# A change to a kernel

A Trainium2 kernel in raw Bass. Each change is traced through the code before it is run; then its result is given, and at the end why.

## The inputs

From the reference program:

~~~python
kernel_name = 'mk_conv_attn_hybrid_d2_conv_nchw128_r4_58730a'
~~~

The reference program's inputs, by name, type and shape:

~~~text
x: float32 [8, 32, 16, 16]
L0_conv_w_dw: float32 [16, 1, 5, 5]
L0_conv_ln_w: float32 [16]
L0_conv_w_off: float32 [3, 16]
L0_conv_wq: float32 [32, 32]
L0_conv_wk: float32 [32, 32]
L0_conv_wv: float32 [32, 32]
L0_conv_wo: float32 [32, 32]
L0_conv_rpe: float32 [4, 31, 31]
L1_ffn_gate_w: float32 [16, 32]
L1_ffn_gate_b: float32 [16]
L1_ffn_weight1: float32 [16, 33, 128]
L1_ffn_weight2: float32 [16, 129, 32]
~~~

## The kernel

This version passes the check below. Parts that the changes do not touch are left out, as marked.

~~~python
from contextlib import ExitStack
import numpy as np
import concourse.bass as bass
from concourse import mybir
F32 = mybir.dt.float32
BF16 = mybir.dt.bfloat16
U32 = mybir.dt.uint32
ALU = mybir.AluOpType
ACT = mybir.ActivationFunctionType
AX = mybir.AxisListType
P = 128
B, C = 8, 32
IMG = 16
M = IMG * IMG
NHALF = M // P
G = 2
# ... lines 17 to 19 left out
KS, STRIDE, PAD = 5, 4, 2
# ... lines 21 to 27 left out
NE, HID = 16, 128
E4 = P // C
EQ = NE // E4
TOPK = 8
NT = 2
B4 = B // NT
# ... lines 34 to 41 stand in the diff
SCORE_BOUND = float(C)
TAKEN = -3e38
SQRT_SET, LN_EXP_SET, GELU_SET = 3, 6, 10
SHUT = 2.0 ** 40
# ... lines 46 to 51 left out
CONST_COLS, NCONST = columns(
    ("same_b", B), ("eps", 1), ("bound", 1), ("head", HG), ("ref_x", 1), ("at_row", 4), ("at_pixel", 3),
    ("points", 2 * N),
    ("ident", P), ("center", P), ("avg", P),
    ("same_b4", NT * B), ("minus_b4", B4), ("row_b", B), ("row_slot", E4), ("frac_x", IMG), ("steps", MAXSHIFT),
    ("shut", P), ("center_c", P))
CONST_CUTS = (0, CONST_COLS["ident"][0], CONST_COLS["same_b4"][0], CONST_COLS["shut"][0], NCONST)
# ... lines 59 to 100 left out
def build(nc, x_in, consts_in, weights_in, w1_in, w2_in, out):
    with ExitStack() as ctx:
        def sb(name, shape, dt=F32):
            return ctx.enter_context(nc.sbuf_tensor(name, shape, dt))
        def sem(name):
            return ctx.enter_context(nc.semaphore(name))
        ps = ctx.enter_context(nc.psum_tensor("ps", [P, 8 * 512], F32))
        def bank(n, cols=512):
            return ps[:, 512 * n:512 * n + cols]
# ... lines 110 to 114 left out
        def const(name):
            lo, hi = CONST_COLS[name]
            return cst[:, lo:hi]
# ... lines 118 to 120 left out
        ident, same_b = const("ident"), const("same_b")
# ... lines 122 to 132 left out
        gate_blk = sb("gate_blk", [P, NT, NE, B])
# ... lines 134 to 155 left out
        vo = sb("vo", [P, G, NT, B4 * C])
# ... lines 157 to 179 left out
        d_prob = sb("d_prob", [P, NHALF, 32, N])
        prob_t = sb("prob_t", [P, NHALF, G, NT, P])
        x_nat = sb("x_nat", [P, NT, M])
        wo_sum = sb("wo_sum", [P, G])
# ... lines 184 to 207 stand in the diff
        g_sum = sb("g_sum", [P, 1])
        g_rec = sb("g_rec", [P, 1])
        chosen = sb("chosen", [P, M])
        top = sb("top", [P, TOPK])
        rest = sb("rest", [P, M])
        rec_row = sb("rec_row", [C, P])
        row_rec = sb("row_rec", [P, B])
        picked_t = sb("picked_t", [P, NHALF, P])
        pooled = sb("pooled", [P, EQ, E4, B])
        hidden_blk = sb("hidden_blk", [P, EQ, E4, E4, B])
        out2_blk = sb("out2_blk", [P, B, C])
        y_sb = sb("y_sb", [P, NT, M])
        xnt_ps = bank(0).rearrange("p (h g c) -> p h g c", h=NHALF, g=G)
# ... lines 221 to 243 stand in the diff
        lg_ps = ps[:, 3072:4096].rearrange("p (h g t k j) -> p h g t k j", h=NHALF, g=G, t=NT, k=HG)
        hid_ps = bank(3, P).rearrange("p (q e b) -> p q e b", q=EQ, e=E4)
        first_banks, second_banks = [(2, 3), (4, 5)], (6, 7)
        late_ps = ps[:, 1024:3072].rearrange("p (b h q) -> p b h q", b=B4, h=NHALF)
        def banks(pair, cols):
            return ps[:, 512 * pair[0]:512 * pair[0] + 1024].rearrange("p (b q) -> p b q", b=2)[:, :, 0:cols]
# ... lines 250 to 261 left out
        xn_turned, xn_tok_copied, x_nat_loaded = sem("xn_turned"), sem("xn_tok_copied"), sem("x_nat_loaded")
# ... lines 263 to 274 left out
        vo_done, vo_copied = sem("vo_done"), sem("vo_copied")
# ... lines 276 to 280 left out
        d_exp_ready, d_rec_ready = sem("d_exp_ready"), sem("d_rec_ready")
        d_prob_ready = [sem(f"d_prob_ready{h}") for h in range(NHALF)]
        prob_turned, prob_copied, att_done = sem("prob_turned"), sem("prob_copied"), sem("att_done")
        ln_c_ready, ln_sq_ready, ln_ss_ready, ln_log_ready, ln_rstd_ready = (
# ... lines 285 to 297 stand in the diff
        pooled_done, pooled_ready, hidden_done = sem("pooled_done"), sem("pooled_ready"), sem("hidden_done")
        hidden_ready = sem("hidden_ready")
        out2_done, out2_ready = sem("out2_done"), sem("out2_ready")
        y_done, y_ready = sem("y_done"), sem("y_ready")
        def conv_view(g, i):
            rows = qpad_ps[g][:, STRIDE * i:STRIDE * i + KS, :]
            return bass.AP(tensor=rows.tensor, offset=rows.offset,
                           ap=[list(rows.ap[0]), [STRIDE, NK], [PADIMG, KS], [1, KS]])
# ... lines 306 to 310 left out
        def tap(engine, product, g, window, shift, weights, x0=0):
            return engine.tensor_tensor(
                product[:, g, :, :, x0:], window[:, :, x0 + shift:IMG + shift].rearrange("p (y h) x -> p h y x", h=HG),
                weights[:, g, x0:].unsqueeze(1).unsqueeze(1).to_broadcast([P, HG, IMG, IMG - x0]), ALU.mult)
        def centred_ps(h):
            return att_ps[h].rearrange("p (b c) -> p b c", b=B)
# ... lines 317 to 327 stand in the diff
                cols = slice(CONST_CUTS[n], CONST_CUTS[n + 1])
                sp.dma_start(cst[:, cols], consts_in[:, cols]).then_inc(const_loaded[n], 16)
            sp.dma_start(x_sb[:, 0, :], x_in[0]).then_inc(x_loaded[0], 16)
            load_const(0)
# ... lines 332 to 336 left out
            for t in range(NT):
                for b in range(B4):
                    sp.dma_start(x_nat[C * b:C * b + C, t, :],
                                 x_in[:, GC * (B4 * t + b):GC * (B4 * t + b) + GC, :]).then_inc(x_nat_loaded, 16)
            sp.wait_ge(y_ready, 1)
            sp.dma_start(out[0], y_sb[:, 0, :]).then_inc(stored, 16)
            sp.wait_ge(stored, 32)
        @block.gpsimd
        def _(pool):
            steps = [0]
            def link(ins):
                steps[0] += 1
# ... lines 349 to 354 stand in the diff
            def blocks(dst, src, n_groups, width):
                return nc.gpsimd.tensor_tensor(
                    dst, src.unsqueeze(2).to_broadcast([P, n_groups, B, width]),
                    same_b.unsqueeze(1).unsqueeze(3).to_broadcast([P, n_groups, B, width]), ALU.mult)
# ... lines 359 to 363 left out
            same_b4 = const("same_b4").rearrange("p (t b) -> p t b", t=NT)
            rpe = weight("rpe").rearrange("p (g k) -> p g k", g=G)
            nc.gpsimd.tensor_tensor(
                rpe_blk[:, :, :, :], rpe.unsqueeze(2).to_broadcast([P, G, 4, HG * RPAD]),
                const("minus_b4").unsqueeze(1).unsqueeze(3).to_broadcast([P, G, 4, HG * RPAD]),
                ALU.mult).then_inc(rpe_blk_ready, 1)
            link(nc.gpsimd.tensor_scalar(wk_s[:, :, :], wkvo[:, 0], QK_SCALE, None, ALU.mult))
# ... lines 371 to 374 left out
            nc.gpsimd.tensor_copy(back_to_n[:, :].rearrange("p (r x) -> p x r", x=NK),
                                  ident.rearrange("p (x r) -> p x r", x=NK)).then_inc(back_to_n_ready, 1)
            pool.wait_ge(off_n_ready, 1)
            for g in range(G):
                blocks(woblk[:, g].unsqueeze(1), wkvo[:, 2, g].unsqueeze(1), 1, C).then_inc(wkvo_ready, 1)
            nc.gpsimd.tensor_tensor(
                gate_blk[:, :, :, :], weight("gate_w").unsqueeze(1).unsqueeze(3).to_broadcast([P, NT, NE, B]),
                same_b4.unsqueeze(2).to_broadcast([P, NT, NE, B]), ALU.mult).then_inc(gate_blk_ready, 1)
# ... lines 383 to 388 left out
            nc.gpsimd.tensor_tensor(odd[:, :], odd_over[:, :], over[:, :, 2], ALU.add).then_inc(masks_ready, 1)
# ... lines 390 to 392 left out
            link(nc.gpsimd.tensor_tensor(dist[:, :, :], frac[:, :].unsqueeze(2).to_broadcast([P, G, IMG]),
                                         const("frac_x").unsqueeze(1).to_broadcast([P, G, IMG]), ALU.subtract))
            nc.gpsimd.tensor_scalar(tap_next[:, :, :], dist[:, :, :], 0.0, None, ALU.max)
            link(nc.gpsimd.tensor_scalar(tap_prev[:, :, :], dist[:, :, :], -1.0, 0.0, ALU.mult, ALU.max))
            pool.wait_ge(hat_smp_ready, 1)
            for h in range(NHALF):
                nc.gpsimd.tensor_tensor(w_smp[:, h], hat_smp[:, h], hat_smp[:, 2], ALU.mult).then_inc(w_smp_ready, 1)
            link(nc.gpsimd.tensor_tensor(tap_both[:, :, :], tap_next[:, :, :], tap_prev[:, :, :], ALU.add))
            nc.gpsimd.tensor_scalar(tap_here[:, :, :], tap_both[:, :, :], -1.0, 1.0, ALU.mult,
                                    ALU.add).then_inc(taps_ready, 1)
# ... lines 403 to 405 left out
            tap(nc.gpsimd, right, 0, win, 1, tap_next).then_inc(part_ready[0], 1)
            tap(nc.gpsimd, here, 0, win, 0, tap_here).then_inc(part_ready[0], 1)
            pool.wait_ge(wo_c_ready, 1)
            for g in range(G):
# ... lines 410 to 436 stand in the diff
            act.dma_start(wts[:, 0:WEIGHT_CUT], weights_in[:, 0:WEIGHT_CUT]).then_inc(weights_loaded[0], 16)
            def load_table(functions):
                nc.scalar.add_instruction(mybir.InstLoadActFuncSet(
                    name=nc.get_next_instruction_name(), act_func_set_id=functions, ins=[], outs=[]))
# ... lines 441 to 444 left out
            nc.scalar.activation(gn_std[:, :], meanvar[:, :, 1], ACT.Sqrt, bias=const("eps")).then_inc(gn_std_ready, 1)
            def copy_q(g):
                act.wait_ge(off_ready, g + 1)
                nc.scalar.activation(q_sb[:, g].rearrange("p (y x) -> p y x", y=IMG), q_ps[g],
                                     ACT.Copy).then_inc(q_copied, 1)
            act.wait_ge(xn_turned, 1)
            nc.scalar.activation(xn_tok[:, :, :, :], xnt_ps, ACT.Copy, scale=0.5).then_inc(xn_tok_copied, 1)
            copy_q(0)
            act.wait_ge(centered, 1)
            nc.scalar.activation(off_sq[:, :], cen_ps, ACT.Square).then_inc(squared, 1)
            act.wait_ge(var_done, 1)
            nc.scalar.activation(off_std[:, :], var_ps, ACT.Sqrt, bias=const("eps")).then_inc(off_std_ready, 1)
# ... lines 457 to 465 left out
            def distance(a, k, axis, place):
                act.wait_ge(points_ready, axis + 1)
                return nc.scalar.activation(a[:, k], points[:, axis], ACT.Abs, bias=const(place)[:, k:k + 1],
                                            scale=-1.0)
# ... lines 470 to 474 left out
            nc.scalar.activation(hat_smp[:, :, :], a_smp[:, :, :], ACT.Relu, bias=1.0, scale=-1.0).then_inc(
                hat_smp_ready, 1)
            act.wait_ge(off_done, 4)
            nc.scalar.activation(half_tanh[:, :], off_ps[2], ACT.Tanh, scale=0.5).then_inc(half_tanh_ready, 1)
            load_table(LN_EXP_SET)
            act.wait_ge(shifts_done, 1)
            nc.scalar.activation(win[:, :, :], row_ps[0][:, :, 0:IMG + 1], ACT.Copy).then_inc(win_copied, 1)
            def copy_heads(w, ready):
                for hh in range(HG):
                    nc.scalar.activation(kv[:, w, :, :, hh], kv_ps[w].rearrange("p g (t j) -> p g t j", t=NT), ACT.Copy,
                                         scale=const("head")[:, hh:hh + 1]).then_inc(ready, 1)
# ... lines 486 to 488 left out
            nc.scalar.activation(d_exp[:, 0], d_sub[:, 0], ACT.Exp).then_inc(d_exp_ready, 1)
# ... lines 490 to 492 left out
            nc.scalar.activation(d_exp[:, 1], d_sub[:, 1], ACT.Exp).then_inc(d_exp_ready, 1)
            act.wait_ge(vo_done, 1)
            nc.scalar.activation(vo_c[:, :, :, :], voc_ps, ACT.Copy).then_inc(vo_copied, 1)
            for h in range(NHALF):
                act.wait_ge(prob_turned, h + 1)
# ... lines 498 to 508 stand in the diff
                                     scale=float(C) ** -0.5).then_inc(ln_sq_ready, 1)
            def keep_centred(h):
                nc.scalar.activation(ln_c[:, h], centred_ps(h), ACT.Copy).then_inc(ln_c_ready, 1)
            square_centred(0)
# ... lines 513 to 519 stand in the diff
            keep_centred(1)
            def exponent(dst, scores):
                return nc.scalar.activation(dst, scores, ACT.Exp, bias=const("bound"))
            for h in range(NHALF):
                act.wait_ge(scores_done, h + 1)
                exponent(e_tok[:, 0:2, h], banks(first_banks[h], M)).then_inc(exp_ready, 1)
            act.wait_ge(scores_done, 3)
            exponent(e_tok[:, 2:4].rearrange("p b h q -> p b (h q)"), banks(second_banks, 512)).then_inc(exp_ready, 1)
            act.wait_ge(scores_done, 4)
# ... lines 529 to 554 stand in the diff
            nc.scalar.activation(hidden_diagonal(), hid_ps, ACT.Gelu).then_inc(hidden_ready, 1)
            act.wait_ge(y_done, 2)
            nc.scalar.activation(y_sb[:, 1, :], y_ps[1], ACT.Copy).then_inc(act_step, 1)
            act.wait_ge(act_step, 1)
            act.dma_start(out[1], y_sb[:, 1, :]).then_inc(stored, 16)
        @block.tensor
        def _(pe):
            mm = nc.tensor.matmul
            def nx_rows(nx):
                return slice(nx * P // NK, (nx + 1) * P // NK)
            def keep_busy(wait, n_bank):
                for _ in range(BUSY[wait]):
                    mm(bank(n_bank, P), zeros[:, :], zeros[:, :], start=True, stop=True)
            pe.wait_ge(zeros_set, 1)
            keep_busy("xn_ready", 7)
# ... lines 570 to 584 left out
            mm(cen_ps, const("center"), off[:, :], start=True, stop=True).then_inc(centered, 1)
            pe.wait_ge(squared, 1)
            mm(var_ps, const("avg"), off_sq[:, :], start=True, stop=True).then_inc(var_done, 1)
# ... lines 588 to 662 left out
            pe.wait_ge(x_nat_loaded, 16 * B)
# ... lines 664 to 677 left out
            keep_busy("d_prob_ready", 0)
            for h in range(NHALF):
                pe.wait_ge(d_prob_ready[h], 1)
                for g in range(G):
                    for t in range(NT):
                        first = 2 * B * g + B * t
                        last = nc.tensor.transpose(
                            pt_ps[:, h, g, t], d_prob[:, h, first:first + B].rearrange("p b n -> p (b n)"), ident)
                last.then_inc(prob_turned, 1)
            keep_busy("prob_copied", 7)
            pe.wait_ge(vo_copied, 1)
            for h in range(NHALF):
                pe.wait_ge(prob_copied, h + 1)
                for t in range(NT):
                    for g in range(G):
                        last = mm(att_ps[h][:, P * t:P * t + P], prob_t[:, h, g, t], vo_c[:, g, t],
# ... lines 694 to 705 stand in the diff
                          stop=True, skip_group_check=True)
            def score_first(h):
                for b in range(2):
                    last = score(bank(first_banks[h][b], M), b, h)
                return last
            def score_second(h):
                for b in range(2, 4):
                    last = score(bank(second_banks[b - 2])[:, M * h:M * h + M], b, h, start=(h == 0))
# ... lines 714 to 810 stand in the diff
                          pooled[:, q].rearrange("p e b -> p (e b)"), start=False, stop=True,
                          skip_group_check=True)
# ... lines 813 to 819 stand in the diff
                    last = mm(out2_ps[E4 * B * q:E4 * B * q + E4 * B],
# ... lines 821 to 832 stand in the diff
            def link(ins):
                steps[0] += 1
                ins.then_inc(dve_step, 1)
                dve.wait_ge(dve_step, steps[0])
            tt = nc.vector.tensor_tensor
            ts = nc.vector.tensor_scalar
            stt = nc.vector.scalar_tensor_tensor
            reduce = nc.vector.tensor_reduce
            nc.vector.memset(zeros[:, :], 0.0).then_inc(zeros_set, 1)
            nc.vector.memset(ps[:, 1024:2048], 0.0).then_inc(qpad_zeroed, 1)
            for g in range(G):
                dve.wait_ge(x_loaded[g], 16)
                link(nc.vector.bn_stats(stats[:, g], x_sb[:, g]))
# ... lines 846 to 849 left out
            tt(wblk[:, 0, 0],
               wq[:, 0].rearrange("p (g o) -> p g o", g=G).unsqueeze(2).to_broadcast([P, G, B, GC]),
               same_b.unsqueeze(1).unsqueeze(3).to_broadcast([P, G, B, GC]), ALU.mult).then_inc(wq_ready, 1)
            dve.wait_ge(gn_std_ready, 1)
            link(nc.vector.reciprocal(gn_rstd[:, :], gn_std[:, :]))
            for g in range(G):
                ts(xn[:, g], x_sb[:, g], meanvar[:, g, 0:1], gn_rstd[:, g:g + 1], ALU.subtract,
                   ALU.mult).then_inc(xn_ready, 1)
            dw = weight("dw").rearrange("p (a b) -> p a b", a=KS).unsqueeze(1).to_broadcast([P, NK, KS, KS])
            for g in range(G):
# ... lines 860 to 863 left out
                reduce(off[:, g * N:(g + 1) * N], taps[:, g].rearrange("p i j k -> p (i j) k"), AX.X,
                       ALU.add).then_inc(off_ready, 1)
# ... lines 866 to 871 left out
            tt(off_nblk[:, :, :, :], off_wblk[:, :, :, :], off_rstd[:, :, :].unsqueeze(2).to_broadcast([P, G, B, N]),
               ALU.mult).then_inc(off_n_ready, 1)
            dve.wait_ge(weights_loaded[1], 16)
            link(reduce(wo_sum[:, :], wkvo[:, 2], AX.X, ALU.add))
            stt(out=wo_c[:, :, :], in0=wo_sum[:, :].unsqueeze(2).to_broadcast([P, G, C]), scalar=-1.0 / C,
                in1=wkvo[:, 2], op0=ALU.mult, op1=ALU.add).then_inc(wo_c_ready, 1)
            for axis in range(2):
                dve.wait_ge(tanh_ready, axis + 1)
                stt(out=points[:, axis].rearrange("p (q n) -> p q n", n=N),
                    in0=th[:, axis].rearrange("p (q n) -> p q n", n=N), scalar=OFFSET,
                    in1=const("points")[:, axis * N:(axis + 1) * N].unsqueeze(1).to_broadcast([P, G * B, N]),
                    op0=ALU.mult, op1=ALU.add).then_inc(points_ready, 1)
            for k in range(4):
                dve.wait_ge(a_rel_ready, k + 1)
                ts(minus_hat_rel[:, k], a_rel[:, k], -1.0, 0.0, ALU.add, ALU.min).then_inc(hat_rel_ready, 1)
# ... lines 887 to 900 left out
            stt(out=xs[:, :, :].rearrange("p g n -> p (g n)"), in0=half_tanh[:, :], scalar=1.0,
                in1=xs_ps.rearrange("p g n -> p (g n)"), op0=ALU.add, op1=ALU.mult).then_inc(xs_ready, 1)
# ... lines 903 to 910 left out
            for h in range(NHALF):
                dve.wait_ge(logits_done, h + 1)
                link(reduce(d_max[:, h], lg_rows[h], AX.X, ALU.max))
                tt(d_sub[:, h], lg_rows[h], d_max[:, h].unsqueeze(2).to_broadcast([P, 32, N]),
                   ALU.subtract).then_inc(d_sub_ready, 1)
            for h in range(NHALF):
                dve.wait_ge(d_exp_ready, h + 1)
                link(reduce(d_sum[:, h], d_exp[:, h], AX.X, ALU.add))
                if h == 0:
                    nc.vector.reciprocal(d_rec[:, h], d_sum[:, h]).then_inc(d_rec_ready, 1)
                else:
                    link(nc.vector.reciprocal(d_rec[:, h], d_sum[:, h]))
                    by_denominator(nc.vector, h).then_inc(d_prob_ready[h], 1)
            def by_token(a):
                return a.unsqueeze(2).to_broadcast([P, B, C])
# ... lines 926 to 932 stand in the diff
                tt(t1[:, h], centred_ps(h) if h else ln_c[:, h], by_token(ln_rstd[:, 0, h]),
# ... lines 934 to 964 stand in the diff
                tt(g_tok[:, h], raw_ps[:, h], ln_rstd[:, 1, h].unsqueeze(1).to_broadcast([P, NE, B]),
                   ALU.mult).then_inc(g_tok_ready, 1)
            dve.wait_ge(g_done, 1)
            link(nc.vector.max(top[:, :], g_ps[0]))
            ts(g_low[:, :], top[:, 0:1], -1.0, None, ALU.mult).then_inc(g_low_ready, 1)
            nc.vector.match_replace(rest[:, :], top[:, :], g_ps[0], TAKEN).then_inc(g_low_ready, 1)
            dve.wait_ge(g_low_ready, 2)
            dve.wait_ge(g_exp_ready, 1)
            for h in range(NHALF):
                tokens = slice(P * h, P * h + P)
                stt(out=chosen[:, tokens], in0=rest[:, tokens], scalar=0.5 * TAKEN, in1=g_exp[:, tokens],
                    op0=ALU.is_le, op1=ALU.mult).then_inc(chosen_ready, 1)
                if h == 0:
# ... lines 978 to 989 stand in the diff
                tt(pooled[C * e:C * e + C, :, e, :],
# ... lines 991 to 1003 stand in the diff
    from concourse.bass_utils import run_bass_kernel_spmd
    x_rows = np.ascontiguousarray(np.asarray(x).reshape(B, G, GC, M).transpose(1, 0, 2, 3).reshape(G, P, M))
    w = np.zeros((P, NWEIGHT), np.float32)
# ... lines 1007 to 1038 left out
~~~

## The check

Each version is built for the chip and then run in the instruction-level simulator with its race detector on. The run must end, and the outputs must be finite and agree with the reference within bounds. A version can fail by a data race, a semaphore race, a deadlock, NaN or inf, wrong values, a read of memory that it has not written, or a refusal by the build. The simulator fills memory that was never written with NaN and refuses most reads of bytes that still belong to an earlier tile.

## Change 1, to the kernel above

~~~diff
--- before.py
+++ after.py
@@ -34,8 +34,8 @@
 EPS = 1e-5
 BUSY = {
     "xn_ready": 45, "off_ready": 22, "off_blk_ready": 28, "w_smp_ready": 20, "xs_ready": 8,
-    "d_prob_ready": 0, "prob_copied": 3, "t1_ready": 20, "t1_copied": 7, "g_tok_ready": 8,
-    "chosen_ready": 14, "hidden_ready": 3, "out2_ready": 2,
+    "d_prob_ready": 0, "prob_copied": 3, "t1_ready": 2, "t1_second": 3, "g_low_ready": 8,
+    "chosen_ready": 8, "pooled_ready": 10, "hidden_ready": 3, "out2_ready": 4,
 }
 QK_SCALE = float(DH) ** -0.5
 OFFSET = 1.0 / NK * 0.5 * (IMG - 1)
@@ -184,24 +184,27 @@
         wo_c = sb("wo_c", [P, G, C])
         woblk_c = sb("woblk_c", [P, G, B, C])
         vo_c = sb("vo_c", [P, G, NT, B4 * C])
-        x2 = sb("x2", [P, NHALF, B, C])
         ln_c = sb("ln_c", [P, NHALF, B, C])
         u = sb("u", [P, NHALF, B, C])
         ln_sq = sb("ln_sq", [P, NHALF, B, C + 1])
-        ln_ss = sb("ln_ss", [P, 2, NHALF, B])
+        ln_ss = sb("ln_ss", [P, NHALF, B])
         ln_log = sb("ln_log", [P, 2, NHALF, B])
         ln_rstd = sb("ln_rstd", [P, 2, NHALF, B])
-        c_scaled = sb("c_scaled", [P, NHALF, B, C])
-        u_sq = sb("u_sq", [P, NHALF, B, C + 1])
+        ones = sb("ones", [P, C])
+        c_t = sb("c_t", [P, NT, M])
+        x_less_c = sb("x_less_c", [P, NT, M])
+        mean_t = sb("mean_t", [P, NT, M])
+        sum_c = sb("sum_c", [P, NT, M])
+        u_sq = sb("u_sq", [P, NT, M])
+        sum_sq = sb("sum_sq", [P, NT, M])
+        sum_log = sb("sum_log", [P, NT, M])
+        sum_rec = sb("sum_rec", [P, NT, M])
+        o_t = sb("o_t", [P, NT, M])
+        res_t = sb("res_t", [P, NT, M])
         t1 = sb("t1", [P, NHALF, B, C])
         t1_t = sb("t1_t", [P, NT, M])
         e_tok = sb("e_tok", [P, B, NHALF, M])
-        e_sum = sb("e_sum", [P, B, NHALF])
-        e_fold = sb("e_fold", [P, 2, 2, M // 2])
-        e_rec = sb("e_rec", [P, B, NHALF])
         ut = sb("ut", [P, NT, M])
-        o_n = sb("o_n", [P, NHALF, B, C])
-        t2 = sb("t2", [P, NHALF, B, C])
         g_tok = sb("g_tok", [P, NHALF, NE, B])
         g_low = sb("g_low", [P, 1])
         g_exp = sb("g_exp", [P, M])
@@ -221,23 +224,27 @@
         off_ps = [bank(n, G * B * N) for n in (0, 1, 4)]
         row_ps = [ps[:, 1024 * g:1024 * g + 1024].rearrange("p (r c) -> p r c", c=RPAD) for g in range(G)]
         pt_ps = ps[:, 0:1024].rearrange("p (h g t m) -> p h g t m", h=NHALF, g=G, t=NT)
-        t1t_ps = [bank(h, NT * P).rearrange("p (t m) -> p t m", t=NT) for h in range(NHALF)]
-        ot_ps = [bank(t, M) for t in range(NT)]
-        y_ps = [bank(t, M) for t in range(NT)]
+        t1t_ps = [bank(6 + h, NT * P).rearrange("p (t m) -> p t m", t=NT) for h in range(NHALF)]
+        conv_ps = bank(0).rearrange("p (t m) -> p t m", t=NT)
+        ct_ps = bank(1).rearrange("p (t m) -> p t m", t=NT)
+        sum_ps = [bank(n, M) for n in (1, 7)]
+        ot_ps = [bank(n, M) for n in (6, 2)]
+        ss_ps = ps[:, 512 + M:512 + M + NHALF * B].rearrange("p (h b) -> p h b", h=NHALF)
+        y_ps = [bank(n, M) for n in (1, 5)]
         qpad_ps = [bank(2 + g, PADIMG * PADIMG).rearrange("p (y x) -> p y x", y=PADIMG) for g in range(G)]
         q_ps = [qpad_ps[g][:, PAD:PAD + IMG, PAD:PAD + IMG] for g in range(G)]
         att_ps = [bank(2 + h, B * C) for h in range(NHALF)]
-        raw_ps = bank(6, NHALF * P).rearrange("p (h e b) -> p h e b", h=NHALF, e=NE)
-        g_ps = [bank(n, M) for n in (3, 7)]
+        raw_ps = bank(5, NHALF * P).rearrange("p (h e b) -> p h e b", h=NHALF, e=NE)
+        g_ps = [bank(n, M) for n in (3, 0)]
         xs_ps = bank(4, G * P).rearrange("p (g n) -> p g n", g=G)
         kv_ps = [bank(n, G * P).rearrange("p (g n) -> p g n", g=G) for n in (5, 4)]
         vo_ps = bank(5).rearrange("p (g t j) -> p g t j", g=G, t=NT)
         voc_ps = bank(4).rearrange("p (g t j) -> p g t j", g=G, t=NT)
-        u_ps = [bank(4 + t, NHALF * P).rearrange("p (h b c) -> p h b c", h=NHALF, b=B4) for t in range(NT)]
-        pickt_ps = [bank(n, P) for n in (4, 5)]
-        recrow_ps = bank(6, P)[0:C]
+        u_ps = bank(4).rearrange("p (t h b c) -> p t h b c", t=NT, h=NHALF, b=B4)
+        pickt_ps = [bank(n, P) for n in (4, 7)]
+        recrow_ps = bank(0, P)[0:C]
         out2_ps = bank(7, C)
-        pool_ps = bank(2, P)[0:C]
+        pool_ps = ps[0:C, 4 * 512 + M:4 * 512 + M + P]
         cen_ps = bank(6, G * N)
         var_ps = bank(7, G * N)
         tx_ps = ps[:, 7 * 512 + 64:7 * 512 + 64 + G]
@@ -285,13 +292,15 @@
             sem("ln_c_ready"), sem("ln_sq_ready"), sem("ln_ss_ready"), sem("ln_log_ready"), sem("ln_rstd_ready"))
         t1_ready, t1_turned = sem("t1_ready"), sem("t1_turned")
         t1_copied = [sem(f"t1_copied{h}") for h in range(NHALF)]
-        folded_ready = sem("folded_ready")
-        scores_done, exp_ready, e_sum_ready = sem("scores_done"), sem("exp_ready"), sem("e_sum_ready")
-        e_rec_ready = sem("e_rec_ready")
-        ut_done, ut_copied, u_turned, x2_ready = sem("ut_done"), sem("ut_copied"), sem("u_turned"), sem("x2_ready")
-        u_copied, raw_done, g_tok_ready, u_sum_ready = sem("u_copied"), sem("raw_done"), sem("g_tok_ready"), sem("u_sum_ready")
-        t2_ready, g_done = sem("t2_ready"), sem("g_done")
-        c_scaled_ready = [sem(f"c_scaled_ready{t}") for t in range(NT)]
+        ones_set, c_turned, c_copied = sem("ones_set"), sem("c_turned"), sem("c_copied")
+        conv_done, x_less_c_ready, mean_ready = sem("conv_done"), sem("x_less_c_ready"), sem("mean_ready")
+        scores_done, exp_ready = sem("scores_done"), sem("exp_ready")
+        sums_done, sum_c_ready, ot_done, ut_ready = sem("sums_done"), sem("sum_c_ready"), sem("ot_done"), sem("ut_ready")
+        sum_sq_ready, u_sq_ready, ss_done = sem("sum_sq_ready"), sem("u_sq_ready"), sem("ss_done")
+        sum_log_ready, sum_rec_ready = sem("sum_log_ready"), sem("sum_rec_ready")
+        o_t_ready, res_ready = sem("o_t_ready"), sem("res_ready")
+        u_turned, u_copied, raw_done, g_tok_ready = sem("u_turned"), sem("u_copied"), sem("raw_done"), sem("g_tok_ready")
+        g_done = sem("g_done")
         g_low_ready, g_exp_ready = sem("g_low_ready"), sem("g_exp_ready")
         chosen_ready, picked_turned, picked_copied = sem("chosen_ready"), sem("picked_turned"), sem("picked_copied")
         g_rec_ready, rec_spread = sem("g_rec_ready"), sem("rec_spread")
@@ -317,11 +326,6 @@
         def by_denominator(engine, h):
             return engine.tensor_tensor(d_prob[:, h], d_exp[:, h], d_rec[:, h].unsqueeze(2).to_broadcast([P, 32, N]),
                                         ALU.mult)
-        def scale_by_sum(engine, t):
-            batches = slice(B4 * t, B4 * t + B4)
-            return engine.tensor_tensor(
-                c_scaled[:, :, batches], ln_c[:, :, batches],
-                e_sum[:, batches].rearrange("p b h -> p h b").unsqueeze(3).to_broadcast([P, NHALF, B4, C]), ALU.mult)
         @block.sync
         def _(sp):
             def load_const(n):
@@ -349,6 +353,7 @@
                 ins.then_inc(pool_step, 1)
                 pool.wait_ge(pool_step, steps[0])
             nc.gpsimd.memset(ln_sq[:, :, :, C:C + 1], EPS).then_inc(eps_set, 1)
+            nc.gpsimd.memset(ones[:, :], 1.0).then_inc(ones_set, 1)
             nc.gpsimd.memset(left[:, :, :, :, 0:1], 0.0).then_inc(left_edge_zeroed, 1)
             nc.gpsimd.memset(pooled[:, :, :, :], 0.0).then_inc(pooled_zeroed, 1)
             nc.gpsimd.memset(hidden_blk[:, :, :, :, :], 0.0).then_inc(hidden_zeroed, 1)
@@ -410,27 +415,10 @@
                 blocks(woblk_c[:, g].unsqueeze(1), wo_c[:, g].unsqueeze(1), 1, C).then_inc(wkvo_ready, 1)
             pool.wait_ge(d_rec_ready, 1)
             by_denominator(nc.gpsimd, 0).then_inc(d_prob_ready[0], 1)
-            def fold(n, e):
-                return nc.gpsimd.tensor_tensor(e_fold[:, n], e[:, :, 0:M // 2], e[:, :, M // 2:], ALU.add)
-            pool.wait_ge(exp_ready, 3)
-            fold(0, e_tok[:, 3]).then_inc(folded_ready, 1)
-            pool.wait_ge(exp_ready, 4)
-            fold(1, e_tok[:, 6:8, 0]).then_inc(folded_ready, 1)
-            pool.wait_ge(ln_c_ready, NHALF)
-            pool.wait_ge(e_sum_ready, NHALF + 2)
-            scale_by_sum(nc.gpsimd, 0).then_inc(c_scaled_ready[0], 1)
-            pool.wait_ge(u_copied, NT)
-            pool.wait_ge(ln_rstd_ready, NHALF + 1)
-            for h in range(NHALF):
-                nc.gpsimd.tensor_tensor(t2[:, h], u[:, h], ln_rstd[:, 1, h].unsqueeze(2).to_broadcast([P, B, C]),
-                                        ALU.mult).then_inc(t2_ready, 1)
-            pool.wait_ge(e_rec_ready, 1)
-            for h in range(NHALF):
-                last = nc.gpsimd.tensor_tensor(
-                    o_n[:, h], u[:, h], e_rec[:, :, h].unsqueeze(2).to_broadcast([P, B, C]), ALU.mult)
-            link(last)
-            for h in range(NHALF):
-                nc.gpsimd.tensor_tensor(x2[:, h], o_n[:, h], ln_c[:, h], ALU.subtract).then_inc(x2_ready, 1)
+            pool.wait_ge(x_nat_loaded, 16 * B)
+            pool.wait_ge(c_copied, NT)
+            nc.gpsimd.tensor_tensor(x_less_c[:, :, :], x_nat[:, :, :], c_t[:, :, :], ALU.subtract).then_inc(
+                x_less_c_ready, 1)
         @block.scalar
         def _(act):
             act.dma_start(x_sb[:, 1, :], x_in[1]).then_inc(x_loaded[1], 16)
@@ -498,11 +486,11 @@
                 nc.scalar.activation(prob_t[:, h], pt_ps[:, h], ACT.Copy).then_inc(prob_copied, 1)
             act.wait_ge(vo_done, 2)
             nc.scalar.activation(vo[:, :, :, :], vo_ps, ACT.Copy).then_inc(vo_copied, 1)
-            def inverse_root(k, h):
-                act.wait_ge(ln_ss_ready, NHALF * k + h + 1)
-                nc.scalar.activation(ln_log[:, k, h], ln_ss[:, k, h], ACT.Ln).then_inc(ln_log_ready, 1)
-                act.wait_ge(ln_log_ready, NHALF * k + h + 1)
-                nc.scalar.activation(ln_rstd[:, k, h], ln_log[:, k, h], ACT.Exp, scale=-0.5).then_inc(ln_rstd_ready, 1)
+            def inverse_root(h):
+                act.wait_ge(ln_ss_ready, h + 1)
+                nc.scalar.activation(ln_log[:, 0, h], ln_ss[:, h], ACT.Ln).then_inc(ln_log_ready, 1)
+                act.wait_ge(ln_log_ready, h + 1)
+                nc.scalar.activation(ln_rstd[:, 0, h], ln_log[:, 0, h], ACT.Exp, scale=-0.5).then_inc(ln_rstd_ready, 1)
             def square_centred(h):
                 act.wait_ge(att_done, h + 1)
                 nc.scalar.activation(ln_sq[:, h, :, 0:C], centred_ps(h), ACT.Square,
@@ -513,7 +501,7 @@
             keep_centred(0)
             square_centred(1)
             for h in range(NHALF):
-                inverse_root(0, h)
+                inverse_root(h)
             act.wait_ge(t1_turned, 1)
             nc.scalar.activation(t1_t[:, :, 0:P], t1t_ps[0], ACT.Copy).then_inc(t1_copied[0], 1)
             act.wait_ge(t1_ready, NHALF)
@@ -529,26 +517,33 @@
             for h in range(NHALF):
                 exponent(e_tok[:, B4:, h], late_ps[:, :, h]).then_inc(exp_ready, 1)
             def square_sums(t):
-                batches = slice(B4 * t, B4 * t + B4)
-                act.wait_ge(u_turned, t + 1)
-                nc.scalar.activation(u_sq[:, :, batches, 0:C], u_ps[t], ACT.Square,
-                                     scale=float(C) ** -0.5).then_inc(ln_sq_ready, 1)
-            for t in range(NT):
-                act.wait_ge(ut_done, t + 1)
-                nc.scalar.activation(ut[:, t], ot_ps[t], ACT.Copy).then_inc(ut_copied, 1)
-                if t == 0:
-                    square_sums(0)
+                act.wait_ge(sums_done, t + 1)
+                nc.scalar.activation(sum_sq[:, t], sum_ps[t], ACT.Square, scale=EPS ** 0.5).then_inc(sum_sq_ready, 1)
+            def square_u(t):
+                act.wait_ge(ut_ready, t + 1)
+                nc.scalar.activation(u_sq[:, t], ut[:, t], ACT.Square).then_inc(u_sq_ready, 1)
+            def log_sums(t):
+                act.wait_ge(sums_done, t + 1)
+                nc.scalar.activation(sum_log[:, t], sum_ps[t], ACT.Ln).then_inc(sum_log_ready, 1)
+            square_sums(0)
+            square_u(0)
             square_sums(1)
-            act.wait_ge(ln_ss_ready, NHALF + NT)
-            nc.scalar.activation(ln_log[:, 1], ln_ss[:, 1], ACT.Ln).then_inc(ln_log_ready, 1)
+            log_sums(0)
+            square_u(1)
+            act.wait_ge(ss_done, 1)
+            nc.scalar.activation(ln_log[:, 1], ss_ps, ACT.Ln, scale=-1.0 / C).then_inc(ln_log_ready, 1)
             act.wait_ge(ln_log_ready, NHALF + 1)
             nc.scalar.activation(ln_rstd[:, 1], ln_log[:, 1], ACT.Exp, scale=-0.5).then_inc(ln_rstd_ready, 1)
-            for t in range(NT):
-                nc.scalar.activation(u[:, :, B4 * t:B4 * t + B4], u_ps[t], ACT.Copy).then_inc(u_copied, 1)
+            act.wait_ge(u_turned, 1)
+            nc.scalar.activation(u[:, :, :, :].rearrange("p h (t b) c -> p t h b c", t=NT), u_ps, ACT.Copy).then_inc(
+                u_copied, 1)
+            log_sums(1)
             act.wait_ge(g_done, 2)
             act.wait_ge(g_low_ready, 1)
             nc.scalar.activation(g_exp[:, :], g_ps[1], ACT.Exp, bias=g_low[:, 0:1],
                                  accum_out=g_sum[:, 0:1]).then_inc(g_exp_ready, 1)
+            act.wait_ge(sum_log_ready, NT)
+            nc.scalar.activation(sum_rec[:, :, :], sum_log[:, :, :], ACT.Exp, scale=-1.0).then_inc(sum_rec_ready, 1)
             load_table(GELU_SET)
             act.wait_ge(hidden_zeroed, 1)
             act.wait_ge(hidden_done, 1)
@@ -694,12 +689,31 @@
                                   start=False, stop=(g == G - 1), skip_group_check=True)
                 last.then_inc(att_done, 1)
             t1_rows = t1[:, :, :, :].rearrange("p h b c -> p h (b c)")
-            keep_busy("t1_ready", 6)
-            for h in range(NHALF):
+            c_rows = ln_c[:, :, :, :].rearrange("p h b c -> p h (b c)")
+            def convolve(t, g):
+                return mm(conv_ps[:, t].rearrange("p (h m) -> p h m", h=NHALF), vo[:, g, t], prob_t[:, :, g, t],
+                          start=(t == 0 and g == 0), stop=(g == G - 1), skip_group_check=True)
+            def turn_c(h):
+                pe.wait_ge(ln_c_ready, h + 1)
+                for t in range(NT):
+                    last = mm(ct_ps[:, t, h * P:(h + 1) * P], c_rows[:, h, P * t:P * t + P], ident,
+                              start=(h == 0 and t == 0), stop=True, is_transpose=True, skip_group_check=True)
+                return last
+            def turn_t1(h):
                 pe.wait_ge(t1_ready, h + 1)
                 for t in range(NT):
                     last = nc.tensor.transpose(t1t_ps[h][:, t], t1_rows[:, h, P * t:P * t + P], ident)
                 last.then_inc(t1_turned, 1)
+            pe.wait_ge(vo_copied, 2)
+            for g in range(G):
+                convolve(0, g)
+            turn_c(0)
+            keep_busy("t1_ready", 5)
+            turn_t1(0)
+            keep_busy("t1_second", 5)
+            turn_t1(1)
+            convolve(1, 0)
+            turn_c(1).then_inc(c_turned, 1)
             def score(scores, b, h, start=True):
                 rows = slice(C * (b % B4), C * (b % B4) + C)
                 return mm(scores, t1_t[rows, b // B4, h * P:(h + 1) * P], t1_t[rows, b // B4, :], start=start,
@@ -714,97 +728,111 @@
                 return last
             def attend(b, h):
                 rows = slice(C * (b % B4), C * (b % B4) + C)
-                return mm(ot_ps[b // B4][rows], t1[:, h, b], e_tok[:, b, h], start=(h == 0), stop=False,
+                return mm(ot_ps[b // B4][rows], t1[:, h, b], e_tok[:, b, h], start=(h == 0), stop=(h == NHALF - 1),
                           skip_group_check=True)
-            def add_residual(t):
-                rows = c_scaled[:, :, B4 * t:B4 * t + B4].rearrange("p h b c -> p h (b c)")
-                pe.wait_ge(c_scaled_ready[t], 1)
+            def add_up(b, h):
+                rows = slice(C * (b % B4), C * (b % B4) + C)
+                return mm(sum_ps[b // B4][rows], ones[:, :], e_tok[:, b, h], start=(h == 0), stop=(h == NHALF - 1),
+                          skip_group_check=True)
+            def sum_squares(squares, t, start=False):
                 for h in range(NHALF):
-                    last = mm(ot_ps[t][:, h * P:(h + 1) * P], rows[:, h], ident, start=False, stop=(h == NHALF - 1),
-                              is_transpose=True, skip_group_check=True)
-                last.then_inc(ut_done, 1)
+                    last = mm(ss_ps[:, h, B4 * t:B4 * t + B4], squares[:, t, h * P:(h + 1) * P], const("minus_b4"),
+                              start=(start and h == 0), stop=True, skip_group_check=True)
+                return last
             def turn_back(t):
-                pe.wait_ge(ut_copied, t + 1)
                 for h in range(NHALF):
-                    last = nc.tensor.transpose(bank(4 + t)[:, h * P:(h + 1) * P], ut[:, t, h * P:(h + 1) * P], ident)
-                last.then_inc(u_turned, 1)
+                    last = mm(bank(4)[:, M * t + h * P:M * t + (h + 1) * P], ut[:, t, h * P:(h + 1) * P], ident,
+                              start=(t == 0 and h == 0), stop=True, is_transpose=True, skip_group_check=True)
+                return last
             def raw_logits(t):
                 for h in range(NHALF):
                     last = mm(raw_ps[:, h].rearrange("p e b -> p (e b)"), ut[:, t, h * P:(h + 1) * P],
                               gate_blk[:, t].rearrange("p e b -> p (e b)"), start=(t == 0 and h == 0),
                               stop=(t == NT - 1), skip_group_check=True)
                 return last
-            keep_busy("t1_copied", 6)
-            pe.wait_ge(ln_c_ready, NHALF)
-            pe.wait_ge(vo_copied, 2)
             for h in range(NHALF):
                 pe.wait_ge(t1_copied[h], 1)
             score_first(0).then_inc(scores_done, 1)
             score_second(0)
             score_first(1).then_inc(scores_done, 1)
             score_second(1).then_inc(scores_done, 1)
+            convolve(1, 1).then_inc(conv_done, 1)
+            pe.wait_ge(ones_set, 1)
+            pe.wait_ge(c_copied, NT)
+            pe.wait_ge(exp_ready, 1)
+            for b in range(2):
+                add_up(b, 0)
             pe.wait_ge(exp_ready, NHALF)
             for h in range(NHALF):
                 for b in range(B4, B):
                     last = score(late_ps[:, b - B4, h], b, h, start=(h == 0))
             last.then_inc(scores_done, 1)
+            for b in range(2):
+                add_up(b, 1)
             pe.wait_ge(exp_ready, NHALF + 1)
             for h in range(NHALF):
+                for b in range(2, B4):
+                    last = add_up(b, h)
+            last.then_inc(sums_done, 1)
+            for h in range(NHALF):
                 for b in range(B4):
-                    attend(b, h)
+                    last = attend(b, h)
+            last.then_inc(ot_done, 1)
             for h in range(NHALF):
                 pe.wait_ge(exp_ready, NHALF + 1 + h + 1)
                 for b in range(B4, B):
-                    attend(b, h)
-            add_residual(0)
-            turn_back(0)
-            add_residual(1)
+                    last = add_up(b, h)
+                if h == NHALF - 1:
+                    last.then_inc(sums_done, 1)
+                for b in range(B4, B):
+                    last = attend(b, h)
+            last.then_inc(ot_done, 1)
+            pe.wait_ge(sum_sq_ready, 1)
+            sum_squares(sum_sq, 0, start=True)
+            pe.wait_ge(u_sq_ready, 1)
+            sum_squares(u_sq, 0)
+            pe.wait_ge(sum_sq_ready, NT)
+            sum_squares(sum_sq, 1)
             pe.wait_ge(gate_blk_ready, 1)
             raw_logits(0)
-            turn_back(1)
+            pe.wait_ge(ut_ready, NT)
             raw_logits(1).then_inc(raw_done, 1)
-            for n in range(2):
+            pe.wait_ge(u_sq_ready, NT)
+            sum_squares(u_sq, 1).then_inc(ss_done, 1)
+            pe.wait_ge(mean_ready, 1)
+            def bias(n):
                 mm(g_ps[n], ident, weight("gate_b").to_broadcast([P, M]), start=True, stop=False, skip_group_check=True)
-            def add_values(t):
-                for g in range(G):
-                    mm(y_ps[t].rearrange("p (h m) -> p h m", h=NHALF), vo[:, g, t], prob_t[:, :, g, t],
-                       start=(g == 0), stop=False, skip_group_check=True)
-            keep_busy("g_tok_ready", 2)
-            for h in range(NHALF):
+            def turn_logits(n, h):
                 pe.wait_ge(g_tok_ready, h + 1)
-                last = mm(g_ps[0][:, h * P:(h + 1) * P], g_tok[:, h].rearrange("p e b -> p (e b)"), ident, start=False,
+                return mm(g_ps[n][:, h * P:(h + 1) * P], g_tok[:, h].rearrange("p e b -> p (e b)"), ident, start=False,
                           stop=(h == NHALF - 1), is_transpose=True, skip_group_check=True)
-            last.then_inc(g_done, 1)
-            for h in range(NHALF):
-                last = mm(g_ps[1][:, h * P:(h + 1) * P], g_tok[:, h].rearrange("p e b -> p (e b)"), ident, start=False,
-                          stop=(h == NHALF - 1), is_transpose=True, skip_group_check=True)
-            last.then_inc(g_done, 1)
-            for t in range(NT):
-                add_values(t)
+            bias(0)
+            turn_back(0)
+            turn_back(1).then_inc(u_turned, 1)
+            turn_logits(0, 0)
+            turn_logits(0, 1).then_inc(g_done, 1)
+            bias(1)
+            turn_logits(1, 0)
+            turn_logits(1, 1).then_inc(g_done, 1)
+            keep_busy("g_low_ready", 5)
             pe.wait_ge(g_low_ready, 2)
             mm(hid_ps.rearrange("p q e b -> p (q e) b"), ident, weight("bias1").unsqueeze(2).to_broadcast([P, NE, B]),
                start=True, stop=False, skip_group_check=True)
-            keep_busy("chosen_ready", 2)
+            keep_busy("chosen_ready", 5)
             for h in range(NHALF):
                 pe.wait_ge(chosen_ready, h + 1)
                 nc.tensor.transpose(pickt_ps[h], chosen[:, h * P:(h + 1) * P], ident).then_inc(picked_turned, 1)
             pe.wait_ge(g_rec_ready, 1)
             mm(recrow_ps, g_rec[:, 0:1].to_broadcast([P, C]), ident, start=True, stop=True).then_inc(rec_spread, 1)
             for h in range(NHALF):
-                pe.wait_ge(t2_ready, h + 1)
+                pe.wait_ge(u_copied, 1)
                 pe.wait_ge(picked_copied, h + 1)
                 for b in range(B):
-                    last = mm(pool_ps[:, NE * b:NE * b + NE], t2[:, h, b, :], picked_t[:, h, b::B],
+                    last = mm(pool_ps[:, NE * b:NE * b + NE], u[:, h, b, :], picked_t[:, h, b::B],
                               start=(h == 0 and b == 0), stop=(h == NHALF - 1), skip_group_check=True)
             last.then_inc(pooled_done, 1)
-            x2_rows = x2[:, :, :, :].rearrange("p h b c -> p h (b c)")
-            pe.wait_ge(x2_ready, NHALF)
-            for t in range(NT):
-                for h in range(NHALF):
-                    mm(y_ps[t][:, h * P:(h + 1) * P], x2_rows[:, h, P * t:P * t + P], ident,
-                       start=False, stop=False, is_transpose=True, skip_group_check=True)
             pe.wait_ge(w1_loaded, 16)
-            mm(y_ps[0], ident, x_nat[:, 0], start=False, stop=False, skip_group_check=True)
+            keep_busy("pooled_ready", 5)
             pe.wait_ge(pooled_ready, E4)
             for q in range(EQ):
                 last = mm(hid_ps[:, q].rearrange("p e b -> p (e b)"), w1_sb[:, q, :],
@@ -813,7 +841,7 @@
             last.then_inc(hidden_done, 1)
             mm(out2_ps, ident, weight("bias2"), start=True, stop=False, skip_group_check=True)
             pe.wait_ge(w2_loaded, 16)
-            keep_busy("hidden_ready", 4)
+            keep_busy("hidden_ready", 5)
             pe.wait_ge(hidden_ready, 1)
             for e in range(E4):
                 for q in range(EQ):
@@ -821,12 +849,13 @@
                               hidden_blk[:, q, e].rearrange("p f b -> p (f b)"), w2_sb[:, E4 * q + e],
                               start=False, stop=(e == E4 - 1), skip_group_check=True)
             last.then_inc(out2_done, 1)
-            mm(y_ps[1], ident, x_nat[:, 1], start=False, stop=False, skip_group_check=True)
+            pe.wait_ge(res_ready, 1)
+            mm(y_ps[1], ident, res_t[:, 1], start=True, stop=False, skip_group_check=True)
             keep_busy("out2_ready", 6)
             for t in range(NT):
                 pe.wait_ge(out2_ready, t + 1)
                 mm(y_ps[t], out2_blk[:, B4 * t:B4 * t + B4].rearrange("p b o -> p (b o)"), chosen[:, :],
-                   start=False, stop=True, skip_group_check=True).then_inc(y_done, 1)
+                   start=(t == 0), stop=True, skip_group_check=True).then_inc(y_done, 1)
         @block.vector
         def _(dve):
             steps = [0]
@@ -926,7 +955,7 @@
             dve.wait_ge(eps_set, 1)
             for h in range(NHALF):
                 dve.wait_ge(ln_sq_ready, h + 1)
-                reduce(ln_ss[:, 0, h], ln_sq[:, h], AX.X, ALU.add).then_inc(ln_ss_ready, 1)
+                reduce(ln_ss[:, h], ln_sq[:, h], AX.X, ALU.add).then_inc(ln_ss_ready, 1)
             dve.wait_ge(ln_c_ready, 1)
             for h in range(NHALF):
                 dve.wait_ge(ln_rstd_ready, h + 1)
@@ -934,31 +963,19 @@
                    ALU.mult).then_inc(t1_ready, 1)
             dve.wait_ge(t1_turned, 2)
             nc.vector.tensor_copy(t1_t[:, :, P:], t1t_ps[1]).then_inc(t1_copied[1], 1)
-            for h in range(NHALF):
-                dve.wait_ge(exp_ready, h + 1)
-                reduce(e_sum[:, 0:2, h], e_tok[:, 0:2, h], AX.X, ALU.add).then_inc(e_sum_ready, 1)
-            def add_up(sums, e):
-                return reduce(sums, e, AX.X, ALU.add)
-            dve.wait_ge(exp_ready, 3)
-            add_up(e_sum[:, 2], e_tok[:, 2])
-            dve.wait_ge(folded_ready, 1)
-            add_up(e_sum[:, 3], e_fold[:, 0]).then_inc(e_sum_ready, 2)
-            dve.wait_ge(exp_ready, 4)
-            add_up(e_sum[:, 4:6, 0], e_tok[:, 4:6, 0])
-            dve.wait_ge(folded_ready, 2)
-            add_up(e_sum[:, 6:8, 0], e_fold[:, 1]).then_inc(e_sum_ready, 1)
-            dve.wait_ge(exp_ready, 5)
-            add_up(e_sum[:, B4:, 1], e_tok[:, B4:, 1]).then_inc(e_sum_ready, 1)
-            dve.wait_ge(e_sum_ready, NHALF + 4)
-            sums = e_sum[:, :, :].rearrange("p b h -> p h b")
-            scale_by_sum(nc.vector, 1).then_inc(c_scaled_ready[1], 1)
-            stt(out=u_sq[:, :, :, C], in0=sums, scalar=EPS, in1=sums, op0=ALU.mult, op1=ALU.mult).then_inc(u_sum_ready, 1)
-            dve.wait_ge(u_sum_ready, 1)
+            dve.wait_ge(c_turned, 1)
             for t in range(NT):
-                batches = slice(B4 * t, B4 * t + B4)
-                dve.wait_ge(ln_sq_ready, NHALF + t + 1)
-                reduce(ln_ss[:, 1, :, batches], u_sq[:, :, batches], AX.X, ALU.add).then_inc(ln_ss_ready, 1)
-            nc.vector.reciprocal(e_rec[:, :, :], e_sum[:, :, :]).then_inc(e_rec_ready, 1)
+                nc.vector.tensor_copy(c_t[:, t], ct_ps[:, t]).then_inc(c_copied, 1)
+            dve.wait_ge(conv_done, 1)
+            dve.wait_ge(x_less_c_ready, 1)
+            tt(mean_t[:, :, :], conv_ps, x_less_c[:, :, :], ALU.add).then_inc(mean_ready, 1)
+            for t in range(NT):
+                dve.wait_ge(c_copied, t + 1)
+                dve.wait_ge(sums_done, t + 1)
+                tt(sum_c[:, t], sum_ps[t], c_t[:, t], ALU.mult).then_inc(sum_c_ready, 1)
+                dve.wait_ge(sum_c_ready, t + 1)
+                dve.wait_ge(ot_done, t + 1)
+                tt(ut[:, t], ot_ps[t], sum_c[:, t], ALU.add).then_inc(ut_ready, 1)
             dve.wait_ge(raw_done, 1)
             dve.wait_ge(ln_rstd_ready, NHALF + 1)
             for h in range(NHALF):
@@ -978,12 +995,17 @@
                     nc.vector.reciprocal(g_rec[:, :], g_sum[:, :]).then_inc(g_rec_ready, 1)
             for h in range(NHALF):
                 dve.wait_ge(picked_turned, h + 1)
-                nc.vector.tensor_copy(picked_t[:, h], pickt_ps[h]).then_inc(picked_copied, 1)
+                tt(picked_t[:, h].rearrange("p (e b) -> p e b", b=B), pickt_ps[h].rearrange("p (e b) -> p e b", b=B),
+                   ln_rstd[:, 1, h].unsqueeze(1).to_broadcast([P, NE, B]), ALU.mult).then_inc(picked_copied, 1)
             dve.wait_ge(g_rec_ready, 1)
             dve.wait_ge(const_loaded[2], 16)
             ts(row_rec[:, :], const("row_b"), g_rec[:, 0:1], None, ALU.mult)
             dve.wait_ge(rec_spread, 1)
             link(nc.vector.tensor_copy(rec_row[:, :], recrow_ps))
+            def divide(t):
+                dve.wait_ge(sum_rec_ready, 1)
+                return tt(o_t[:, t], ot_ps[t], sum_rec[:, t], ALU.mult).then_inc(o_t_ready, 1)
+            divide(0)
             dve.wait_ge(pooled_zeroed, 1)
             dve.wait_ge(pooled_done, 1)
             for e in range(E4):
@@ -991,13 +1013,19 @@
                    pool_ps.rearrange("p (b q e) -> p e q b", q=EQ, e=E4)[:, e],
                    rec_row[:, :].rearrange("p (q e b) -> p e q b", q=EQ, e=E4)[:, e],
                    ALU.mult).then_inc(pooled_ready, 1)
+            divide(1)
+            dve.wait_ge(mean_ready, 1)
+            for n, t in enumerate((1, 0)):
+                dve.wait_ge(o_t_ready, NT if t else 1)
+                tt(res_t[:, t], o_t[:, t], mean_t[:, t], ALU.add).then_inc(res_ready, 1)
             dve.wait_ge(out2_done, 1)
             for t in range(NT):
                 batches = slice(B4 * t, B4 * t + B4)
                 tt(out2_blk[:, batches], out2_ps.unsqueeze(1).to_broadcast([P, B4, C]),
                    row_rec[:, batches].unsqueeze(2).to_broadcast([P, B4, C]), ALU.mult).then_inc(out2_ready, 1)
             dve.wait_ge(y_done, 1)
-            nc.vector.tensor_copy(y_sb[:, 0, :], y_ps[0]).then_inc(y_ready, 1)
+            dve.wait_ge(res_ready, NT)
+            tt(y_sb[:, 0, :], y_ps[0], res_t[:, 0], ALU.add).then_inc(y_ready, 1)
 def kernel(x, L0_conv_w_dw, L0_conv_ln_w, L0_conv_w_off, L0_conv_wq, L0_conv_wk, L0_conv_wv, L0_conv_wo, L0_conv_rpe,
            L1_ffn_gate_w, L1_ffn_gate_b, L1_ffn_weight1, L1_ffn_weight2):
     import concourse.bacc as bacc
~~~

### Trace

1. The diff, in order.
   - `BUSY`: new counts and keys (`t1_second`, `g_low_ready`, `pooled_ready`).
   - SBUF: `x2`, `c_scaled`, `e_sum`, `e_fold`, `e_rec`, `o_n`, `t2` go. `ones`, `c_t`, `x_less_c`, `mean_t`, `sum_c`, `sum_sq`, `sum_log`, `sum_rec`, `o_t`, `res_t` come, and `u_sq` is reshaped.
   - PSUM: `t1t_ps` 6,7; `conv_ps` 0; `ct_ps` 1; `sum_ps` 1,7; `ot_ps` 6,2; `ss_ps` bank 1 columns 256:272; `y_ps` 1,5; `raw_ps` 5; `g_ps` 3,0; `u_ps` 4; `pickt_ps` 4,7; `recrow_ps` 0; `pool_ps` bank 4 from column 256.
   - Semaphores renamed to match; `scale_by_sum` removed.
   - Pool: sets `ones`, forms `x_less_c`; folds, `t2`, `x2` removed.
   - ACT: squares, logs and exponents of sums; `u` copied once.
   - PE: `convolve`, `turn_c`, `add_up`, `sum_squares`; residual matmuls removed.
   - DVE: `c_t`, `mean_t`, `sum_c`, `ut`, scaled `picked_t`, `divide`, `res_t`, final add.

2. `BUSY` keys: every new `keep_busy` name exists. Target bank 5 is free at `t1_ready`, because `pe.wait_ge(vo_copied, 2)` covers ACT's read of `vo_ps`. At `g_low_ready`, `raw_ps` has been read, by `g_tok_ready` 2. Closed. SBUF: about ten 2 KiB buffers come and about six go, so growth is small and the total cannot be formed.

3. Is `t1t_ps` in banks 6,7 clear of `lg_ps`? The last DVE read there feeds `d_sub`, then `d_exp`, `d_rec`, `d_prob_ready`, which PE waited for. `score_second` reuses 6,7 after both `t1_copied` waits. Closed.

4. Does `convolve(1, 0)` keep its partial sum? The start at t=0, g=0 clears all of bank 0. Columns 256:512 are first overwritten, then `convolve(1, 1)` adds to them. The intervening matmuls use other banks. `turn_c` likewise starts once in bank 1 and fills four disjoint 128-column pieces. Closed.

5. Can `turn_c(1)` and ACT block each other? `keep_centred(1)` follows `t1_turned` 1 and `t1_ready` 2. PE issues `turn_t1(0)` first and `t1_ready` comes from DVE. No cycle. DVE's `mean_t` needs `conv_done` and Pool's `x_less_c_ready`, and both precede the sums. `square_u(0)` needs `ut_ready` 1, which needs `ot_done` 1, available before the late half. No cycle.

6. Are sums accumulated correctly? `add_up(0, 0)` starts rows 0:32 of bank 1 and `add_up(0, 1)` adds there; b=3 uses rows 96:128, and b=7 uses the same rows in bank 7. Each quadrant is separate. `ct_ps` in bank 1 was read, by `pe.wait_ge(c_copied, NT)`. `ones` has `ones_set`. Closed on data.

7. Who reads bank 1 once the sums are ready? ACT: `act.wait_ge(sums_done, t + 1)`, then `activation(sum_sq[:, t], sum_ps[t], ACT.Square, ...)`. DVE: `dve.wait_ge(sums_done, t + 1)`, then `tt(sum_c[:, t], sum_ps[t], c_t[:, t], ALU.mult)`. For t=0 both wait for 1 and read the same 256 columns of bank 1 on all partitions. DVE also waits `c_copied`, which its own earlier copies satisfy. No semaphore stands between the two reads. For t=1 the same pair meets in bank 7. The Trainium skill's PSUM page says any two different engines on one bank × quadrant at once raise `PSUM_COLLISION`, reads against reads included.

8. Does another wait separate them by accident? ACT's next step, `square_u(0)`, waits `ut_ready` 1, after DVE's read, but `square_sums(0)` is before it. DVE waits nothing from ACT newer than the exponents. For t=0, DVE may be delayed by `mean_t` and ACT by the two late exponents, so overlap there depends on timing. For t=1, ACT reaches `square_sums(1)` after `u_sq[0]`, and DVE reaches `sum_c[1]` after `ut[0]`; both follow `ut_ready` 1 closely. Unordered.

9. PE against readers: `ss_ps` lies in bank 1 beside `sum_ps[0]`. PE waits `sum_sq_ready` 2, then `sum_squares(sum_sq, 1)` writes bank 1. ACT, straight after `square_sums(1)`, runs `log_sums(0)`, reading bank 1. That semaphore releases the write just as the read begins. Columns are disjoint, which the same page says does not help. The first `sum_squares` is likewise unordered with DVE's `sum_c[0]`.

10. A further sharing: `ot_ps[1]` is bank 2. For h=0, PE waits `exp_ready` 4 and issues `attend(4, 0)` into columns 0:256. ACT is then reading `late_ps[:, :, 1]`, whose b=0 part is columns 256:512 of bank 2. The old `ot_ps` banks 0,1 avoided this. Printed unchanged code orders same-bank readers: `keep_centred(1)` waits `t1_ready` 2 though both it and DVE only read bank 3, and `g_ps` holds two copies so that DVE and ACT use different banks.

11. Is the result right apart from timing? Before, `ot_ps` took `c_scaled`, so `o_n` = attended/sum + c, and `x2` subtracts `ln_c`: the net contribution is attended/sum. Now `ot_ps` holds only `attend`, and c enters only `ut`. `divide` reads `ot_ps[t]`, while `mean_t` adds `conv_ps` and `x_less_c` = x − c. Is +c added anywhere else in `res_t` or `y`? `y_ps` takes `res_t[:, 1]` and `out2_blk` only. The output is short by c. This is a second fault, on every schedule, though it shows only in the final comparison.

12. Remaining places. `ss_ps` with −1 indicators and `scale=-1.0 / C` gives mean square plus eps·sum². `picked_t` carries the rstd that `t2` carried. `recrow_ps` in bank 0 follows `g_exp` through `g_rec_ready`. `pool_ps` in bank 4 follows `picked_copied` 1 and `u_copied`. `keep_busy("out2_ready", 6)` overwrites `ot_ps[0]` only after `res_ready` 1, behind both divides. These close. DVE's two-input operations take at most one PSUM tensor each, which is legal.

13. Weighing. Steps 7, 9 and 10 leave engines on one PSUM bank with nothing ordering them, and step 9's release makes overlap close to certain. These are met mid-run. Step 11's missing c is certain but shows only when outputs are compared. The forecast is a PSUM bank conflict first, with wrong values the alternative if the detector looks only at overlapping bytes.

Verdict before the run: it fails with a data race (chance of passing: 6 in 100).

### Result

The version failed with a data race.

~~~text
PsumBankConflict: PSUM bank conflict (core 0): Activation READ(ps) and the earlier DVE READ(ps) both use PSUM bank 1, partitions 0-31, and nothing orders them: the earlier instruction is DVE instruction #60 and engine Activation is only synchronized with DVE instructions through #58.
Prior Instruction I-878 : DVE TensorTensor wait:S[sums_done]>=1 out=[dt.float32@sum_c_set:[[512, 128], [1, 256]]] in=[dt.float32@ps_set+512:[[4096, 128], [1, 256]], dt.float32@c_t_set:[[512, 128], [1, 256]]] op=AluOpType.mult  update:S[sum_c_ready]++1
Current Instruction I-228 : ACT Activation wait:S[sums_done]>=1 out=[dt.float32@sum_sq_set:[[512, 128], [1, 256]]] in=[dt.float32@ps_set+512:[[4096, 128], [1, 256]], 0, 0.0031622776601683794, 0] func=ActivationFunctionType.Square  update:S[sum_sq_ready]++1
~~~

## Trying a fix

Step 7 found it: DVE #60, `sum_c`, and ACT's `sum_sq` Square both wait for `sums_done` 1 and read bank 1; ACT knows DVE through #58. ACT must wait for `sum_c_ready`. Steps 9, 10 and 11 name further faults, mended too: `log_sums(0)`, late `attend`, `divide`.

~~~diff
--- before.py
+++ after.py
@@ -518,5 +518,5 @@
                 exponent(e_tok[:, B4:, h], late_ps[:, :, h]).then_inc(exp_ready, 1)
             def square_sums(t):
-                act.wait_ge(sums_done, t + 1)
+                act.wait_ge(sum_c_ready, t + 1)
                 nc.scalar.activation(sum_sq[:, t], sum_ps[t], ACT.Square, scale=EPS ** 0.5).then_inc(sum_sq_ready, 1)
             def square_u(t):
@@ -524,10 +524,10 @@
                 nc.scalar.activation(u_sq[:, t], ut[:, t], ACT.Square).then_inc(u_sq_ready, 1)
             def log_sums(t):
-                act.wait_ge(sums_done, t + 1)
+                act.wait_ge(sum_c_ready, t + 1)
                 nc.scalar.activation(sum_log[:, t], sum_ps[t], ACT.Ln).then_inc(sum_log_ready, 1)
+            log_sums(0)
             square_sums(0)
             square_u(0)
             square_sums(1)
-            log_sums(0)
             square_u(1)
             act.wait_ge(ss_done, 1)
@@ -783,6 +783,6 @@
                 for b in range(B4, B):
                     last = add_up(b, h)
-                if h == NHALF - 1:
-                    last.then_inc(sums_done, 1)
+            last.then_inc(sums_done, 1)
+            for h in range(NHALF):
                 for b in range(B4, B):
                     last = attend(b, h)
@@ -1005,5 +1005,5 @@
             def divide(t):
                 dve.wait_ge(sum_rec_ready, 1)
-                return tt(o_t[:, t], ot_ps[t], sum_rec[:, t], ALU.mult).then_inc(o_t_ready, 1)
+                return tt(o_t[:, t], ut[:, t], sum_rec[:, t], ALU.mult).then_inc(o_t_ready, 1)
             divide(0)
             dve.wait_ge(pooled_zeroed, 1)
~~~

DVE's read now precedes both ACT reads of each sum bank, and `sum_sq_ready` 1 releases PE only after `log_sums(0)`. Late attends follow `exp_ready` 5, past ACT's last read of bank 2. Dividing `ut` restores c. The new waits close no cycle: `sum_c` needs only sums that PE issues before it waits for squares. Numerical bounds and readers in left-out lines remain the risk, a modest one beside the traced orders. Chance of passing: 85 in 100.

The patched version passed the check.

The run passed and shows the five edits sufficient together; none was tested alone, and nothing ran on a chip. The patch cures the fault. "Needs only sums" in the forecast is too narrow: `sum_c` also reads `c_t[:, t]` and stands behind `mean_t` in DVE's order. Given up, among other things, is the overlap of the late `attend(b, 0)` with ACT's last exponent. No other printed place needs mending.

## Why change 1 failed

The rule comes from the message and from the Trainium skill's PSUM page: two engines may not touch one bank × quadrant at once, reads included. Before the change the sums never lay in PSUM: DVE reduced `e_tok` into `e_sum` in SBUF. `ot_ps` had ACT as its only reader, in `activation(ut[:, t], ot_ps[t], ACT.Copy)`. So neither result had both ACT and DVE reading it from one bank.

A chip would likely be harmed as well: both reads are released by one semaphore, and the skill page measures mostly wrong data and `PSUM_COLLISION` for a ScalarE read beside a VectorE read. The chip was not run.

The trace in hindsight. Step 7 decided it, and step 8 rules out an accidental order. Step 2's "about ten 2 KiB buffers come and about six go" holds with the reshaped `u_sq` counted on both sides; without it nine come and five go, the same net of four. Step 5's "both precede the sums" holds for `conv_done` in PE's order only; nothing orders Pool's `x_less_c_ready` before the sums. Its finding of no cycle stands, because Pool waits there for `x_nat_loaded` and `c_copied` and for no sum. Steps 9, 10 and 11 name further faults that the failing run did not report; none stands in the patched version, where `log_sums(0)` precedes `square_sums(0)`, the late `attend` calls follow the last exponent, and `divide` reads `ut`. Step 13's "close to certain" is a timing guess. Step 3 rests on the left-out `lg_rows`, and step 12's −1 on the left-out values of `minus_b4`.

To carry over. When a change gives one PSUM result to both ACT and DVE, check that one read is ordered after the other's completion, directly or through a third engine, or that each engine reads its own copy in another bank. A shared producer semaphore alone can release both into the same bank and quadrants at once. Check every small accumulator placed in spare columns of that bank the same way.
